# A change to a kernel

A Trainium2 kernel in raw Bass. Each change is traced through the code before it is run; then its result is given, and at the end why.

## The inputs

From the reference program:

~~~python
kernel_name = 'mk_decoder_postln_d2_seqx_r8_f0a696'
~~~

The reference program's inputs, by name, type and shape:

~~~text
x: float32 [2, 256, 256]
ctx_2048: float32 [2, 512, 256]
mask_BxS2_bk0: bool [2, 512]
L0_attn_W_qkv: float32 [768, 256]
L0_attn_W_out: float32 [256, 256]
L0_ffn_gate_w: float32 [8, 256]
L0_ffn_W: float32 [256, 256]
L0_ffn_atoms: float32 [64, 2048]
L0_ffn_expert_atom_weights: float32 [8, 64]
L0_ffn_importance: float32 [8, 2048]
L0_ffn_mask_idx: int32 [2048]
L1_attn_Wq: float32 [256, 256]
L1_attn_Wk: float32 [256, 256]
L1_attn_Wv: float32 [256, 256]
L1_attn_Wo: float32 [256, 256]
L1_xattn_Wq: float32 [256, 256]
L1_xattn_bq: float32 [256]
L1_xattn_Wkv: float32 [256, 512]
L1_xattn_bkv: float32 [512]
L1_xattn_Wp: float32 [256, 256]
L1_xattn_bp: float32 [256]
L1_ffn_w_gate: float32 [256, 64]
L1_ffn_w_shared_up: float32 [256, 128]
L1_ffn_w_shared_down: float32 [64, 256]
L1_ffn_w_up: float32 [64, 256, 64]
L1_ffn_w_down: float32 [64, 32, 256]
~~~

## The kernel

This version passes the check below. Parts that the changes do not touch are left out, as marked.

~~~python
import math
from contextlib import ExitStack
import numpy as np
import concourse.bass as bass
from concourse import mybir
from concourse.alu_op_type import AluOpType as ALU
ACT = mybir.ActivationFunctionType
AX = mybir.AxisListType
F32 = mybir.dt.float32
BF16 = mybir.dt.bfloat16
I32 = mybir.dt.int32
I16 = mybir.dt.int16
U32 = mybir.dt.uint32
U8 = mybir.dt.uint8
P = 128
B, S, D = 2, 256, 256
N = B * S
TT = N // P
DC = D // P
M = 512
MT = M // P
KT = B * MT
# ... lines 23 to 27 left out
HU = 4
UC = P // (HU * DH1)
HX, DHX = 16, 16
PAIR = 2 * DHX
KW = 64
E1, HE, HS, TOPK, CAP = 64, 32, 64, 6, 128
# ... lines 34 to 36 left out
LOWEST = -3.0e38
# ... lines 38 to 43 left out
NORM_AT = 11
def build(nc, t, out):
    with ExitStack() as ctx:
        def sb(name, shape, dt=F32):
            return ctx.enter_context(nc.sbuf_tensor(name, shape, dt))
        sems = {}
        def sem(name):
            if name not in sems:
                sems[name] = ctx.enter_context(nc.semaphore(name))
            return sems[name]
        ps = ctx.enter_context(nc.psum_tensor("ps", [P, 8 * 512], F32))
        def bank(k, n=1):
            return ps[:, 512 * k:512 * (k + n)]
        x_tok = [sb("x_even", [P, TT, D]), sb("x_odd", [P, TT, D])]
        xT = [sb("xT_even", [P, DC, N]), sb("xT_odd", [P, DC, N])]
        res = sb("res", [P, TT, D])
# ... lines 60 to 66 left out
        ctxT = sb("ctxT", [P, DC, B * M])
        ctx_tok = sb("ctx_tok", [P, KT, D])
        mask_u8 = sb("mask_u8", [P, B, M], U8)
        mask_add = sb("mask_add", [P, B, M])
        valid = sb("valid", [P, B])
# ... lines 72 to 79 left out
        wpx = sb("wpx", [P, DC, D])
# ... lines 81 to 84 left out
        w_router1 = sb("w_router1", [P, DC, E1])
        w_su = sb("w_su", [P, DC, 2 * HS])
        w_sd = sb("w_sd", [HS, D])
        ident = sb("ident", [P, P])
# ... lines 89 to 104 left out
        def carve(where, at, shape, dt=F32, rows=P):
            words = math.prod(shape) * mybir.dt.size(dt) // 4
            assert at + words <= area[where].shape[1], (where, at, shape)
            v = area[where][0:rows, at:at + words]
            if dt != F32:
                v = v.bitcast(dt)
            if len(shape) == 2:
                v = v.rearrange("p (a b) -> p a b", a=shape[0])
            if len(shape) == 3:
                v = v.rearrange("p (a b c) -> p a b c", a=shape[0], b=shape[1])
            return v
# ... lines 116 to 129 left out
        s2 = carve("a", 8 * N, [TT, M])
        p2 = carve("a", 0, [TT, M])
        pT2 = carve("a", 4 * M, [TT, MT, P])
# ... lines 133 to 161 left out
        vTx = carve("a", 13 * N, [DC, B * M])
        kx = carve("a", 17 * N, [KT, D])
# ... lines 164 to 167 left out
        vr = carve("a", 10 * N, [B * M])
        ivT = carve("a", 22 * N, [DC, B * M], BF16)
        kTx = carve("b", 0, [HX // 2, B * M], BF16)
        px = carve("b", 8 * N, [PX, B * M], I16)
        ivh = carve("b", 14 * N, [KT * HX, PAIR], BF16)
        qstack = carve("a", 0, [TT, HX * KW], BF16)
# ... lines 174 to 188 stand in the diff
        gate1T = carve("b", 0, [N], rows=E1)
        silu = carve("b", N, [2, N])
        gated = carve("b", 3 * N, [2, N])
        hidden = carve("b", 5 * N, [2, N])
        shared = carve("b", 7 * N, [N], rows=HS)
        score1 = carve("b", 8 * N, [TT, E1])
        hot = carve("b", 8 * N + TT * E1, [TOPK, E1])
        picked = carve("b", 8 * N + TT * E1 + TOPK * E1, [TT, E1])
        picked_b = carve("b", 8 * N + 2 * TT * E1 + TOPK * E1, [TT, E1], BF16)
        gate1 = carve("b", 8 * N + 3 * TT * E1 + TOPK * E1, [TT, E1])
        base = 8 * N + 4 * TT * E1 + TOPK * E1
        gate1S, gate1L = carve("b", base, [N], BF16), carve("b", base + N // 2, [N], BF16, rows=E1)
        silu_shared = carve("b", base + N, [N], rows=HS)
        top1, idx1, idx1f = tiny([TT, 8]), tiny([TT, 8], U32), tiny([TT, 8])
        sum1, rsum1 = tiny([TT]), tiny([TT])
        def proj(i):
# ... lines 205 to 210 stand in the diff
            by_act = by_scalar(u)
            eng.wait_ge(sem("pTx_act" if by_act else "pTx_dve"), sum(by_scalar(k) == by_act for k in range(u + 1)))
        def unit_s1(u):
            return bank(2 * (u % 2), 2).rearrange("p (b j k) -> p b j k", b=2, j=HU)
        def unit_p1(u):
# ... lines 216 to 227 left out
        def _(sp):
            def load(name, dst, src, of=None):
                sp.dma_start(dst, src).then_inc(sem("in_" + (of or name)), 16)
# ... lines 231 to 243 left out
            load("x", x_tok[0][:], t["x"].rearrange("(i p) d -> p i d", p=P))
# ... lines 245 to 253 left out
            load("wpx", wpx[:], t["wpx"].rearrange(two, p=P), of="stage5")
            load("bqx", bqx[:], t["bqx"], of="stage5")
            load("bpx", bpx[:], t["bpx"], of="stage5")
            load("w_router1", w_router1[:], t["w_router1"].rearrange(two, p=P), of="stage6")
            load("w_su", w_su[:], t["w_su"].rearrange(two, p=P), of="stage6")
            load("w_sd", w_sd[:], t["w_sd"], of="stage6")
            if STAGES >= 6:
                sp.wait_ge(sem("qTx_ps"), HX // 2)
                load("w_up", w_up.rearrange("p c k h -> p (c k h)"), t["w_up"])
                sp.wait_ge(sem("px_ready"), TT * HX)
                sp.wait_ge(sem("ox_ps"), TT * HX)
                load("w_down", w_down, t["w_down"].rearrange("(g p) d -> p g d", p=P))
            for i in range(TT):
                sp.wait_ge(sem(f"x_ready{STAGES}"), i + 1)
                sp.dma_start(out[i * P:(i + 1) * P, :], x_tok[STAGES % 2][:, i, :]).then_inc(sem("out_done"), 16)
            sp.wait_ge(sem("out_done"), 16 * TT)
        @block.gpsimd
        def _(pool):
            link = linker(pool, "pool_chain")
            def select(buf, pattern, base, mult, op, fill):
                return pool.affine_select(out=buf, in_=buf, compare_op=op, fill=fill, base=base,
                                          pattern=pattern, channel_multiplier=mult)
# ... lines 276 to 278 left out
            link(pool.memset(ident[:], 0.0))
            pool.memset(keep_state[:, S:S + 1], 0.0)
            link(select(ident[:], [[-1, P]], 0, 1, ALU.not_equal, 1.0))
# ... lines 282 to 290 left out
            pool.memset(pair_rows[:], 1.0)
# ... lines 292 to 301 left out
            link(select(pair_rows[:], [[1, D]], 0, -DHX, ALU.is_ge, 0.0))
            link(select(pair_rows[:], [[-1, D]], DHX - 1, DHX, ALU.is_ge, 0.0))
            for half in (spread[0:E1, :], spread[E1:2 * E1, :]):
                link(select(half, [[1, NG * P]], 0, -HE, ALU.is_ge, 0.0))
                link(select(half, [[-1, NG * P]], HE - 1, HE, ALU.is_ge, 0.0))
            pool.sem_inc(sem("const_ready"), 1)
            def linear_numerator(c):
# ... lines 309 to 311 left out
                pool.tensor_tensor(out=num, in0=phi_q, in1=kv_sum, op=ALU.mult).then_inc(sem("num_ready"), 1)
            def inverse_deviation(n, i):
                pool.wait_ge(sem("var_ready"), nth(n, i))
                link(pool.tensor_scalar(var_eps[:, i:i + 1], meanvar[:, i, 1:2], EPS_LN, None, ALU.add))
                pool.tensor_tensor(out=rstd[:, i:i + 1], in0=var_eps[:, i:i + 1], in1=minus_half[:, i:i + 1],
                                   op=ALU.pow).then_inc(sem("rstd_ready"), 1)
# ... lines 318 to 323 left out
            def stack_keys(k):
# ... lines 325 to 328 left out
                rest = kres[:, s, :].rearrange("p (h d) -> p h d", h=HX)
                part = kstack[:, s, :].rearrange("p (h w) -> p h w", h=HX)
                scale = ksc[:, k, :].unsqueeze(2).broadcast_to([P, HX, DHX])
                pool.tensor_tensor(out=z, in0=r, in1=scale, op=ALU.mult).then_inc(sem("ks_ready"), 1)
# ... lines 333 to 336 left out
                link(pool.tensor_tensor(out=rest, in0=z, in1=part[:, :, 0:DHX], op=ALU.subtract))
                link(pool.tensor_copy(part[:, :, DHX:2 * DHX], rest))
                pool.tensor_tensor(out=part[:, :, 2 * DHX:3 * DHX], in0=rest, in1=part[:, :, DHX:2 * DHX],
                                   op=ALU.subtract).then_inc(sem("kstack_ready"), 1)
            for n in range(1, STAGES + 1):
                if n == 3:
                    pool.wait_ge(sem("x_ready2"), TT)
                    link(pool.memset(kstack, 0.0))
                    for k in range(KT):
                        stack_keys(k)
                if n == 5:
                    pool.wait_ge(sem("x_ready4"), TT)
                    pool.memset(qTx, 0.0).then_inc(sem("qTx_cleared"), 1)
                    pool.wait_ge(sem("in_stage5"), 4 * 16)
                    pool.wait_ge(sem("xT_ps"), nth(4, TT - 1))
                    pool.tensor_tensor(out=x_tok[0][:], in0=x_tok[0][:], in1=bpx[:].unsqueeze(1).broadcast_to([P, TT, D]),
                                       op=ALU.add).then_inc(sem("bias_added"), 1)
                    for u in range(TT * HX):
# ... lines 355 to 363 stand in the diff
                    pool.memset(v1, 0.0).then_inc(sem("v1_cleared"), 1)
                    pool.memset(ivh, 0.0).then_inc(sem("ivh_cleared"), 1)
        @block.scalar
        def _(act):
            link = linker(act, "act_chain")
# ... lines 369 to 371 left out
            act.activation(mix, mix, ACT.Exp, bias=mix_z[:, 0:1], accum_out=mix_z[:, 1:2]).then_inc(sem("mixexp_ready"), 1)
# ... lines 373 to 380 left out
            act.activation(mixT, bank(7)[0:NA, 0:E0], ACT.Copy).then_inc(sem("mixT_ready"), 1)
            act.wait_ge(sem("in_keys"), 3 * 16)
            for v in range(DC * B):
                c, half = divmod(v, B)
                act.wait_ge(sem("vTx_ps"), v + 1)
                act.activation(vTx[:, c, half * M:(half + 1) * M], bank(6 + v % 2), ACT.Identity,
                               bias=bvx[:, c:c + 1]).then_inc(sem("vTx_ready"), 1)
            for k in range(KT):
                act.wait_ge(sem("kx_ps"), k + 1)
                act.activation(kx[:, k, :], bank(k % 2)[:, 0:D], ACT.Copy).then_inc(sem("kx_out"), 1)
            def to_xT(n):
                for i in range(TT):
                    act.wait_ge(sem("xT_ps"), nth(n, i))
                    slot = bank(4 + i % 2)[:, 0:D].rearrange("p (c t) -> p c t", c=DC)
                    act.activation(xT[n % 2][:, :, i * P:(i + 1) * P], slot, ACT.Copy).then_inc(sem(f"xT_ready{n}"), 1)
            def stage2():
                for i in range(TT):
                    act.wait_ge(sem("nb2_ready"), i + 1)
                    act.activation(p2[:, i, :], s2[:, i, :], ACT.Exp, bias=nb2[:, i:i + 1], scale=1.0 / 16,
                                   accum_out=z2[:, i:i + 1]).then_inc(sem("p2_ready"), 1)
# ... lines 401 to 403 left out
            def evac2(i):
                act.wait_ge(sem("pT2_ps"), i + 1)
                act.activation(pT2[:, i].rearrange("p k q -> p (k q)"), bank(4 + i % 2), ACT.Copy).then_inc(sem("pT2_ready"), 1)
            def stage3():
                act.wait_ge(sem("xT_ready2"), TT)
                act.activation(x_parts[0], xT[0][:], ACT.Copy).then_inc(sem("x_high_ready"), 1)
# ... lines 410 to 412 left out
                act.activation(gate0T, bank(0)[0:E0, :], ACT.Copy).then_inc(sem("gate0T_ready"), 1)
                for j in range(SJ + 2):
                    if j < SJ:
# ... lines 416 to 418 left out
                        act.activation(vals[:, j % 2, :], bank(3 + j % 2 * 2), ACT.Copy).then_inc(sem("vals_ready"), 1)
                    if j - 2 >= TURN_AT and j % 2 == TURN_AT % 2:
                        k = (j - 2 - TURN_AT) // 2
                        act.wait_ge(sem("kTx_ps"), k + 1)
                        act.activation(kTx[:, :, k * P:(k + 1) * P], bank(4).bitcast(BF16).rearrange("p (c t) -> p c t", c=HX // 2),
                                       ACT.Copy).then_inc(sem("kTx_ready"), 1)
            def stage4():
                for c in range(DC):
                    act.wait_ge(sem("qk1_ps"), 2 * c + 2)
                    act.wait_ge(sem("head_sel_ready"), 1)
                    for j in range(HU):
                        a = act.activation(kT1[:, c, j, :], bank(2 * c + 1), ACT.Copy, scale=head_sel[:, j:j + 1])
                    a.then_inc(sem("kT1_ready"), 1)
                for u in range(TT * H1 // HU):
                    i, g = divmod(u, H1 // HU)
# ... lines 434 to 437 left out
                    for j in range(HU):
                        a = act.activation(unit_p1(u)[:, j, 0:nk, :], s1[u % 2][:, j, 0:nk * P].rearrange("p (b k) -> p b k", b=nk),
                                           ACT.Exp, bias=nmx1[:, u % 2, j:j + 1], scale=-1.0,
                                           accum_out=z1[:, i, HU * g + j:HU * g + j + 1])
                    a.then_inc(sem("p1_ready"), 1)
            def stage5():
                act.wait_ge(sem("q_rounded"), 1)
                act.activation(qstack.rearrange("p i (h w) -> p (i h) w", w=KW)[:, :, 3 * DHX:KW],
                               qx.rearrange("p i (h d) -> p (i h) d", d=DHX), ACT.Copy).then_inc(sem("qstack_filled"), 1)
                act.wait_ge(sem("qTx_cleared"), 1)
                for c in range(HX // 2):
# ... lines 449 to 486 stand in the diff
                def silu_of(g):
                    act.wait_ge(sem("up_ps"), g + 1)
                    if g >= 2:
                        act.wait_ge(sem("hidden_ready"), g - 1)
                    act.activation(silu[:, g % 2, :], bank(g % 2), ACT.Silu).then_inc(sem("silu_ready"), 1)
# ... lines 492 to 494 left out
                act.activation(gate1T, bank(5)[0:E1, :], ACT.Copy).then_inc(sem("gate1T_ready"), 1)
# ... lines 496 to 506 left out
        def _(pe):
            def dense(dst, lhsT, rhs, start=True, stop=True, **kw):
                for c in range(DC):
                    mm = pe.matmul(dst, lhsT(c), rhs(c), start=start and c == 0, stop=stop and c == DC - 1, **kw)
                return mm
            pe.wait_ge(sem("in_xT"), 16)
            pe.wait_ge(sem("in_w_qkv0"), 16)
            for c in range(DC):
                for k, m in enumerate((1, 2, 0)):
                    mm = dense(bank(3 * c + k), lambda d: w_qkv0[:, d, D * m + P * c:D * m + P * (c + 1)],
# ... lines 517 to 520 left out
            pe.transpose(bank(7)[0:NA, 0:E0], mix, ident[0:E0, 0:E0]).then_inc(sem("mixT_ps"), 1)
            pe.wait_ge(sem("in_ctxT"), 16)
            pe.wait_ge(sem("in_keys"), 3 * 16)
            for v in range(DC * B):
                c, half = divmod(v, B)
# ... lines 526 to 529 left out
                dense(bank(6 + v % 2), lambda d: wkvx[:, d, D + c * P:D + (c + 1) * P],
                      lambda d: ctxT[:, d, half * M:(half + 1) * M]).then_inc(sem("vTx_ps"), 1)
            pe.wait_ge(sem("exp_ready"), 1)
            pe.wait_ge(sem("phi_ready"), 1)
            def keys(k):
                if k >= 2:
                    pe.wait_ge(sem("kx_out"), k - 1)
                dense(bank(k % 2)[:, 0:D], lambda d: ctxT[:, d, k * P:(k + 1) * P], lambda d: wkvx[:, d, 0:D]).then_inc(sem("kx_ps"), 1)
            for k in range(KT):
                keys(k)
            pe.wait_ge(sem("vTx_ready"), DC * B)
            pe.wait_ge(sem("lin_ready"), DC)
            pe.wait_ge(sem("in_w_out0"), 16)
            for i in range(TT):
                dense(proj(i), lambda c: lin[:, c, i * P:(i + 1) * P], lambda c: w_out0[:, c, :]).then_inc(sem("proj1"), 1)
# ... lines 545 to 549 left out
            def transpose_x(n):
                for i in range(TT):
                    pe.wait_ge(sem(f"x_ready{n}"), i + 1)
                    if n == 3 and i == 0:
                        pe.wait_ge(sem("kTx_ready"), KT)
                    if i >= 2:
                        pe.wait_ge(sem(f"xT_ready{n}"), i - 1)
                    for c in range(DC):
                        mm = pe.transpose(bank(4 + i % 2)[:, c * P:(c + 1) * P], x_tok[n % 2][:, i, c * P:(c + 1) * P], ident[:])
# ... lines 559 to 561 left out
            def stage2():
                pe.wait_ge(sem("in_ctxT"), 16)
                for i in range(TT):
                    b = i // (TT // B)
                    pe.wait_ge(sem("kx_out"), KT)
                    pe.wait_ge(sem("xT_ready1"), i + 1)
                    dense(bank(i), tile_of(1, i), lambda c: ctxT[:, c, b * M:(b + 1) * M]).then_inc(sem("s2_ps"), 1)
                pe.wait_ge(sem("in_ctx"), 16)
                pe.wait_ge(sem("xT_ready1"), TT)
                for i in range(TT + 1):
                    if i < TT:
# ... lines 573 to 575 left out
                        for k in range(MT):
                            mm = pe.transpose(bank(4 + i % 2)[:, k * P:(k + 1) * P], p2[:, i, k * P:(k + 1) * P], ident[:])
# ... lines 578 to 580 left out
                    if i:
                        b = (i - 1) // (TT // B)
# ... lines 583 to 643 left out
            def stage4():
                pe.wait_ge(sem("in_stage4"), 4 * 16)
                pe.wait_ge(sem("xT_ready3"), TT)
                for c in range(DC):
                    for k, w in ((0, wq1), (1, wk1)):
                        dense(bank(2 * c + k), lambda d: w[:, d, c * P:(c + 1) * P], lambda d: xT[1][:, d, :]).then_inc(sem("qk1_ps"), 1)
                for i in range(TT):
                    dense(bank(4 + i // 2)[:, D * (i % 2):D * (i % 2) + D], tile_of(3, i), lambda d: wv1[:, d, :]).then_inc(sem("v1_ps"), 1)
                for c in range(DC):
                    for k in range(KT):
# ... lines 654 to 656 left out
                def scores(u):
                    i, g8 = divmod(u, H1 // HU)
# ... lines 659 to 661 left out
                    for b in range(nk):
                        kt = i - nk + 1 + b
                        dst = unit_s1(u)[:, b]
                        mm = pe.matmul(dst, qT1[:, g8, i * P:(i + 1) * P], kT1[:, g8 // UC, :, kt * P:(kt + 1) * P], start=True, stop=True)
                    mm.then_inc(sem("s1_ps"), 1)
                def turn(u):
                    i, g8 = divmod(u, H1 // HU)
# ... lines 669 to 672 left out
                    for j in range(HU):
                        for b in range(nk):
                            at = (2 * j + b) * P
                            mm = pe.transpose(bank(4, 2)[:, at:at + P], unit_p1(u)[:, j, b, :], ident[:])
                    mm.then_inc(sem("pT1_ps"), 1)
                def apply(u):
                    i, g8 = divmod(u, H1 // HU)
                    nk = 1 + i % 2
                    pe.wait_ge(sem("pT1_ready"), u + 1)
                    if g8 == 0 and u:
                        pe.wait_ge(sem("sums1_out"), i)
                    if u == 0:
                        pe.wait_ge(sem("ivtok_ready"), DC)
                    g = g8 % UC
                    dst = bank(6)[g * HU * DH1:(g + 1) * HU * DH1, g8 // UC * P:(g8 // UC + 1) * P]
                    for j in range(HU):
                        for b in range(nk):
                            kt = i - nk + 1 + b
                            mm = pe.matmul(dst, v1[:, (kt * (H1 // HU) + g8) * HU + j, :], unit_pT1(u)[:, j, b, :],
                                           start=j == 0 and b == 0, stop=j == HU - 1 and b == nk - 1)
                    mm.then_inc(sem("o1_ps"), 1)
                def turn_z(i):
                    pe.wait_ge(sem("rz1_ready"), i + 1)
                    if i:
                        pe.wait_ge(sem("res4_ready"), i)
                    pe.transpose(bank(7)[0:H1, 0:P], rz1[:, i, :], ident[:]).then_inc(sem("rzT1_ps"), 1)
                def spread_z(i):
                    pe.wait_ge(sem("rzT1_ready"), i + 1)
                    for c in range(DC):
                        mm = pe.matmul(bank(7)[:, (1 + c) * P:(2 + c) * P], head_rows[:, c * P:(c + 1) * P], rzT1,
                                       start=True, stop=True)
                    mm.then_inc(sem("zf1_ps"), 1)
                def project(i):
                    pe.wait_ge(sem("att1_ready"), i + 1)
                    dense(bank(7)[:, 0:D], lambda c: attT1[:, i % 2, c, :], lambda c: wo1[:, c, :]).then_inc(sem("proj4"), 1)
# ... lines 708 to 713 left out
                for u in range(units + 1):
# ... lines 715 to 718 left out
                    if u % per == 1 and u > per:
                        turn_z(u // per - 1)
                    if u % per == 2 and u > per:
                        spread_z(u // per - 1)
                    if u % per == 4 and u > per:
                        project(u // per - 1)
                    if u:
                        apply(u - 1)
                turn_z(TT - 1)
                spread_z(TT - 1)
                project(TT - 1)
            def stage5():
                pe.wait_ge(sem("in_stage5"), 4 * 16)
                pe.wait_ge(sem("xT_ready4"), TT)
                for i in range(TT):
                    dense(bank(i // 2)[:, D * (i % 2):D * (i % 2) + D], tile_of(4, i), lambda d: wqx[:, d, :]).then_inc(sem("qx_ps"), 1)
# ... lines 735 to 742 left out
                                          qstack[:, i, c * P:(c + 1) * P], ident_b[:])
                    mm.then_inc(sem("qTx_ps"), 1)
                pe.wait_ge(sem("qTx_even"), HX // 2)
                pe.wait_ge(sem("qTx_odd"), HX // 2)
                pe.wait_ge(sem("kTx_ready"), KT)
# ... lines 748 to 754 stand in the diff
                        mm = pe.matmul(bank(2 * (u % 2) + half), qTx[:, h // 2, h % 2, i * P:(i + 1) * P],
                                       kTx[:, h // 2, half * 512:(half + 1) * 512], start=True, stop=True)
                    mm.then_inc(sem("sx_ps"), 1)
                def turn(u):
                    pe.wait_ge(sem("px_ready"), u + 1)
                    if u >= 2:
                        pTx_ready(pe, u - 2)
                    for k in range(KT):
# ... lines 763 to 790 stand in the diff
                for u in range(units + 1):
                    if u + 3 < units:
# ... lines 793 to 811 stand in the diff
                    pe.wait_ge(sem("xT_ready5"), i + 1)
                    mm = dense(bank(7)[:, E1 * i:E1 * (i + 1)], tile_of(5, i), lambda c: w_router1[:, c, :])
                mm.then_inc(sem("score1_ps"), 1)
                def up(g):
                    if g >= 2:
# ... lines 817 to 819 left out
                    dense(bank(g % 2), lambda c: w_up[:, c, 0, rows], xs)
                    dense(bank(2 + g % 2), lambda c: w_up[:, c, 1, rows], xs).then_inc(sem("up_ps"), 1)
                def spread_gates(g):
                    rows = slice(g * P, (g + 1) * P)
                    pe.matmul(bank(4 + g % 2), spread[:, rows], gate1S, start=True, stop=False)
                    pe.matmul(bank(4 + g % 2), spread[0:E1, rows], gate1L, start=False, stop=True).then_inc(sem("spread_even" if g % 2 == 0 else "spread_odd"), 1)
# ... lines 826 to 829 left out
                for i in range(TT):
                    for k in range(i + 1):
                        mm = pe.matmul(bank(6)[:, E1 * i:E1 * (i + 1)], (tri_b if k == i else ones_b)[:], picked_b[:, k, :],
# ... lines 833 to 835 left out
                for i in range(TT):
                    mm = pe.transpose(bank(5)[0:E1, i * P:(i + 1) * P], gate1[:, i, :], ident[:])
# ... lines 838 to 848 left out
                dense(bank(5), lambda c: w_su[:, c, :], lambda c: xT[1][:, c, :]).then_inc(sem("shared_ps"), 1)
# ... lines 850 to 873 left out
        def _(dve):
            link = linker(dve, "dve_chain")
            TS, TTN, STT = dve.tensor_scalar, dve.tensor_tensor, dve.scalar_tensor_tensor
# ... lines 877 to 882 left out
            link(dve.reciprocal(mix_z[:, 2:3], mix_z[:, 1:2]))
            TS(mix, mix, mix_z[:, 2:3], None, ALU.mult).then_inc(sem("mix_ready"), 1)
# ... lines 885 to 889 left out
            def mask_rows():
# ... lines 891 to 893 left out
                link(TS(mask_add[:], mask_add[:], -1.0, -16 * MASKED, ALU.add, ALU.mult))
            def weigh_entries():
                dve.wait_ge(sem("imp_ready"), 1)
                for k in range(NS // 512):
                    dve.wait_ge(sem("delta_ps"), k + 1)
                    w = weighted[:, 512 * k:512 * (k + 1)]
                    TTN(out=w, in0=bank(k)[0:E0, :], in1=w, op=ALU.mult).then_inc(sem("weighted_ready"), 1)
            for c in range(DC):
                dve.wait_ge(sem("exp_ready"), 2 * c + 1)
                link(STT(out=phi_k, in0=exp_kq[:, 0, :], scalar=1.0, in1=relu_kq[:, 0, :], op0=ALU.min, op1=ALU.add))
                link(TTN(out=kv, in0=phi_k, in1=bank(3 * c + 1), op=ALU.mult))
                if c:
                    dve.wait_ge(sem("num_ready"), c)
                dve.tensor_tensor_scan(kv_sum, keep_state[:], kv, 0.0, ALU.mult, ALU.add)
                link(dve.tensor_tensor_scan(k_sum, keep_state[:], phi_k, 0.0, ALU.mult, ALU.add))
                dve.wait_ge(sem("exp_ready"), 2 * c + 2)
                STT(out=phi_q, in0=exp_kq[:, 1, :], scalar=1.0, in1=relu_kq[:, 1, :], op0=ALU.min,
                    op1=ALU.add).then_inc(sem("phi_ready"), 1)
                dve.wait_ge(sem("phi_ready"), c + 1)
                dve.sem_inc(sem("sums_ready"), 1)
                link(TTN(out=den, in0=phi_q, in1=k_sum, op=ALU.mult))
                link(TS(den, den, EPS_LIN, None, ALU.add))
                link(dve.reciprocal(den, den))
                dve.wait_ge(sem("num_ready"), c + 1)
                TTN(out=lin[:, c, :], in0=num, in1=den, op=ALU.mult).then_inc(sem("lin_ready"), 1)
            mask_rows()
            def norm_stats(n, i):
                link(dve.bn_stats(stats[:, i, :], res[:, i, :]))
                dve.bn_aggr(meanvar[:, i, :], stats[:, i, :]).then_inc(sem("var_ready"), 1)
            def norm_scale(n, i):
                dve.wait_ge(sem("rstd_ready"), nth(n, i))
                TS(x_tok[n % 2][:, i, :], res[:, i, :], meanvar[:, i, 0:1], rstd[:, i:i + 1],
                   ALU.subtract, ALU.mult).then_inc(sem(f"x_ready{n}"), 1)
# ... lines 927 to 939 left out
            def stage2():
                for i in range(TT):
# ... lines 942 to 944 left out
                    TS(nb2[:, i:i + 1], mx2[:, i:i + 1], -1.0 / 16, None, ALU.mult).then_inc(sem("nb2_ready"), 1)
# ... lines 946 to 952 left out
            def residual(n):
                def add(i):
                    projected(n, i)
                    link(TTN(out=res[:, i, :], in0=proj(i), in1=x_tok[(n - 1) % 2][:, i, :], op=ALU.add))
                return add
            def stage3():
# ... lines 959 to 967 left out
                TTN(out=gap0, in0=top0[:, :, 1], in1=top0[:, :, 0], op=ALU.subtract).then_inc(sem("gap0_ready"), 1)
# ... lines 969 to 978 left out
                TTN(out=gate0, in0=hot0, in1=hot1, op=ALU.add).then_inc(sem("gate0_ready"), 1)
# ... lines 980 to 982 left out
                TTN(out=x_parts[2], in0=x_rest, in1=x_parts[1], op=ALU.subtract).then_inc(sem("x_parts_ready"), 1)
# ... lines 984 to 1000 left out
                def quantise_values(c):
                    dve.wait_ge(sem("vTx_ready"), B * (c + 1))
# ... lines 1003 to 1008 left out
                for j in range(SJ):
# ... lines 1010 to 1012 left out
                    TTN(out=prod[:, j % 2, :], in0=bank(2 if j % 2 else 1), in1=vals[:, j % 2, :],
                        op=ALU.mult).then_inc(sem("prod_ready"), 1)
# ... lines 1015 to 1018 left out
            def stage4():
# ... lines 1020 to 1038 left out
                def maxima(u):
# ... lines 1040 to 1043 left out
                    for j in range(HU):
                        m = dve.tensor_tensor_reduce(s1[u % 2][:, j, 0:nk * P].rearrange("p (b k) -> p b k", b=nk),
                                                     unit_s1(u)[:, 0:nk, j, :], window[:, 2 - nk:2, :], -1.0, -LOWEST,
                                                     ALU.add, ALU.min, nmx1[:, u % 2, j:j + 1])
# ... lines 1048 to 1055 left out
                def invert_z(i):
                    dve.wait_ge(sem("p1_ready"), H1 // HU * (i + 1))
                    dve.reciprocal(rz1[:, i, :], z1[:, i, :]).then_inc(sem("rz1_ready"), 1)
# ... lines 1059 to 1064 left out
                def normalise(i):
                    dve.wait_ge(sem("zf1_ps"), i + 1)
                    dve.wait_ge(sem("sums1_out"), i + 1)
                    a = attT1[:, i % 2].rearrange("p c q -> p (c q)")
                    TTN(out=a, in0=bank(7)[:, P:P + D], in1=a, op=ALU.mult).then_inc(sem("att1_ready"), 1)
                def add(i):
                    dve.wait_ge(sem("proj4"), i + 1)
                    TTN(out=res[:, i, :], in0=bank(7)[:, 0:D], in1=x_tok[1][:, i, :], op=ALU.add).then_inc(sem("res4_ready"), 1)
                    dve.wait_ge(sem("res4_ready"), i + 1)
# ... lines 1074 to 1079 left out
                for c in range(DC):
                    dve.wait_ge(sem("iv_ps"), c + 1)
                    src = bank(6 + c).bitcast(BF16).rearrange("p (k g j d) -> p k g j d", k=KT, j=2, d=DHX)
                    dst = ivh.rearrange("p (k c g j) (l d) -> p k c g j l d", k=KT, c=DC, j=2, l=2)
                    for j in range(2):
                        v = dve.tensor_copy(dst[:, :, c, :, j, j, :], src[:, :, :, j, :])
                    v.then_inc(sem("ivtok_ready"), 1)
                for u in range(units):
# ... lines 1088 to 1092 left out
                    if i >= 0 and u % per == 3:
                        normalise(i)
# ... lines 1095 to 1097 left out
                    if i >= 0 and u % per == 0:
                        invert_z(i)
                    if i >= 0 and u % per == 5:
                        add(i)
                        norm_stats(4, i)
                    if i >= 0 and u % per == 6:
                        norm_scale(4, i)
                invert_z(TT - 1)
                take_sums(TT - 1)
                take_z(TT - 1)
                normalise(TT - 1)
                add(TT - 1)
                norm_stats(4, TT - 1)
                norm_scale(4, TT - 1)
            def stage5():
                dve.wait_ge(sem("in_stage5"), 4 * 16)
                for i in range(0, TT, 2):
                    dve.wait_ge(sem("qx_ps"), i + 2)
                    TTN(out=qx[:, i:i + 2, :], in0=bank(i // 2).rearrange("p (i d) -> p i d", i=2),
                        in1=bqx[:].unsqueeze(1).broadcast_to([P, 2, D]), op=ALU.add).then_inc(sem("qx_ready"), 1)
                dve.wait_ge(sem("qx_ready"), TT // 2)
                scale = DHX ** -0.5
                flat = qx.rearrange("p i d -> p (i d)")
                heads = flat.rearrange("p (h d) -> p h d", d=DHX)
                qam_, qsc_, qrs_ = (z.rearrange("p i h -> p (i h)") for z in (qam, qsc, qrs))
                link(dve.tensor_reduce(qam_, heads, AX.X, ALU.max, apply_absolute_value=True))
                link(TS(qsc_, qam_, scale / 127, 1e-8, ALU.mult, ALU.max))
                link(dve.reciprocal(qrs_, qsc_))
                link(TTN(out=heads, in0=heads, in1=qrs_.unsqueeze(2).broadcast_to([P, TT * HX, DHX]), op=ALU.mult))
                link(TS(flat, flat, scale, ROUND, ALU.mult, ALU.add))
# ... lines 1128 to 1133 left out
                dve.wait_ge(sem("qTx_cleared"), 1)
                for c in range(HX // 2):
                    dve.wait_ge(sem("qTx_ps"), c + 1)
                    dve.tensor_copy(qTx[KW:2 * KW, c, 1, :], bank(6 + c % 2)[KW:2 * KW, 0:N // 2].bitcast(BF16)).then_inc(sem("qTx_odd"), 1)
                def maximum(u):
# ... lines 1139 to 1163 stand in the diff
                maximum(1)
                for u in range(units):
                    if u + 2 < units:
# ... lines 1167 to 1188 stand in the diff
                for i in range(TT):
                    last = dve.max(top1[:, i, :], score1[:, i, :])
                link(last)
                for i in range(TT):
                    last = dve.max_index(idx1[:, i, :], top1[:, i, :], score1[:, i, :])
                link(last)
                link(dve.tensor_copy(idx1f, idx1))
                link(dve.tensor_reduce(sum1, top1[:, :, 0:TOPK], AX.X, ALU.add))
                link(dve.reciprocal(rsum1, sum1))
                for i in range(TT):
                    link(TTN(out=hot, in0=idx1f[:, i, 0:TOPK].unsqueeze(2).broadcast_to([P, TOPK, E1]), in1=ids, op=ALU.is_equal))
                    link(dve.tensor_reduce(picked[:, i, :], hot.rearrange("p k e -> p e k"), AX.X, ALU.add))
                    dve.tensor_copy(picked_b[:, i, :], picked[:, i, :]).then_inc(sem("picked_ready"), 1)
                link(TTN(out=gate1, in0=picked, in1=score1, op=ALU.mult))
                link(TTN(out=gate1, in0=gate1, in1=rsum1.unsqueeze(2).broadcast_to([P, TT, E1]), op=ALU.mult))
                dve.wait_ge(sem("count_ps"), 1)
                flat = gate1.rearrange("p i e -> p (i e)")
                STT(out=flat, in0=bank(6)[:, 0:TT * E1], scalar=float(CAP), in1=flat, op0=ALU.is_le, op1=ALU.mult).then_inc(sem("gate1_ready"), 1)
                dve.wait_ge(sem("gate1T_ready"), 1)
                high, middle = gate1S[0:E1, :], gate1S[E1:2 * E1, :]
                link(dve.tensor_copy(high, gate1T))
                link(TTN(out=gate1T, in0=gate1T, in1=high, op=ALU.subtract))
                link(dve.tensor_copy(middle, gate1T))
                TTN(out=gate1L, in0=gate1T, in1=middle, op=ALU.subtract).then_inc(sem("gate1S_ready"), 1)
                for g in range(NG):
                    s = g % 2
                    dve.wait_ge(sem("silu_ready"), g + 1)
                    link(TTN(out=gated[:, s, :], in0=bank(2 + s), in1=silu[:, s, :], op=ALU.mult))
# ... lines 1217 to 1219 left out
                    TTN(out=hidden[:, s, :], in0=bank(4 + s), in1=gated[:, s, :], op=ALU.mult).then_inc(sem("hidden_ready"), 1)
                    if g == 0:
                        dve.wait_ge(sem("silu_shared_ready"), 1)
                        TTN(out=shared, in0=bank(5)[0:HS, :], in1=silu_shared, op=ALU.mult).then_inc(sem("shared_ready"), 1)
# ... lines 1224 to 1230 left out
def _layout(a):
# ... lines 1232 to 1234 left out
    ctx = a["ctx_2048"].reshape(B * M, D)
    idx = a["L0_ffn_mask_idx"]
    return {
        "x": x, "xT": x.T, "w_qkv0": a["L0_attn_W_qkv"].T, "w_out0": a["L0_attn_W_out"].T,
        "ctx": ctx, "ctxT": ctx.T, "mask": rows(a["mask_BxS2_bk0"], (B, M)),
# ... lines 1240 to 1243 left out
        "wqx": a["L1_xattn_Wq"], "wkvx": a["L1_xattn_Wkv"], "wpx": a["L1_xattn_Wp"],
# ... lines 1245 to 1247 left out
        "w_up": a["L1_ffn_w_up"].reshape(E1, DC, P, 2, HE).transpose(2, 1, 3, 0, 4).reshape(P, -1), "w_down": a["L1_ffn_w_down"].reshape(E1 * HE, D),
    }
def kernel(**inputs):
# ... lines 1251 to 1263 left out
    return r.results[0]["out_0_dram"].reshape(B, S, D)
~~~

## The check

Each version is built for the chip and then run in the instruction-level simulator with its race detector on. The run must end, and the outputs must be finite and agree with the reference within bounds. A version can fail by a data race, a semaphore race, a deadlock, NaN or inf, wrong values, a read of memory that it has not written, or a refusal by the build. The simulator fills memory that was never written with NaN and refuses most reads of bytes that still belong to an earlier tile.

## Change 1, to the kernel above

~~~diff
--- before.py
+++ after.py
@@ -174,15 +174,15 @@
         qTx = carve("b", 18 * N, [HX // 2, 2, N], BF16)
         qx = carve("a", 10 * N, [TT, D])
         pair_rows = sb("pair_rows", [HX, D])
-        rzTx = sb("rzTx", [HX, P])
-        attTx = sb("attTx", [P, 2, DC, P])
+        rzTx = sb("rzTx", [HX, 2 * P])
+        attTx = sb("attTx", [P, DC, 2 * P])
         kam, ksc, krs = tiny([KT, HX]), tiny([KT, HX]), tiny([KT, HX])
         vam, vsc, vrs = tiny([DC]), tiny([DC]), tiny([DC])
         qam, qsc, qrs = tiny([TT, HX]), tiny([TT, HX]), tiny([TT, HX])
         mxx, nbx = tiny([TT * HX]), tiny([TT * HX])
         zx, rzx = tiny([TT, HX]), tiny([TT, HX])
         sx = carve("a", DC * E1 * 2 * HE, [3, B * M])
-        pTx = carve("a", DC * E1 * 2 * HE + 3 * B * M, [2, KT * P], BF16)
+        pTx = [carve("a", DC * E1 * 2 * HE + 3 * B * M, [KT, 2 * P], BF16), carve("b", 26 * N, [KT, 2 * P], BF16)]
         w_up = carve("a", 0, [DC, 2, E1 * HE])
         w_down = carve("a", DC * E1 * 2 * HE, [NG, D])
         spread = sb("spread", [2 * E1, NG * P], BF16)
@@ -205,6 +205,9 @@
             return bank(6 + i // 2)[:, D * (i % 2):D * (i % 2) + D]
         def nth(n, i):
             return TT * (n - 1) + i + 1
+        def unit5(u):
+            b, rest = divmod(u, 2 * HX)
+            return b, rest // 2, rest % 2
         def by_scalar(u):
             return u % SHARE[1] in SHARE[0]
         def pTx_ready(eng, u):
@@ -355,9 +358,11 @@
                         pool.wait_ge(sem("maxx_ready"), u + 1)
                         pool.tensor_scalar(nbx[:, u:u + 1], mxx[:, u:u + 1], -1.0, math.log(255.0),
                                            ALU.mult, ALU.add).then_inc(sem("biasx_ready"), 1)
-                        if u > HX and u % HX == NORM_AT - 1:
-                            inverse_deviation(5, u // HX - 1)
-                for i in range(TT - 1 if n == 5 else 0, TT):
+                        if u - 2 * HX == NORM_AT - 1:
+                            inverse_deviation(5, 0)
+                        if u - 2 * HX == NORM_AT + 1:
+                            inverse_deviation(5, 1)
+                for i in range(TT // 2 if n == 5 else 0, TT):
                     inverse_deviation(n, i)
                 if n == 3 and STAGES > 3:
                     pool.wait_ge(sem("x_ready3"), TT)
@@ -449,38 +454,38 @@
                     act.wait_ge(sem("qTx_ps"), c + 1)
                     act.activation(qTx[0:KW, c, 0, :], bank(6 + c % 2)[0:KW, 0:N // 2].bitcast(BF16), ACT.Copy).then_inc(sem("qTx_even"), 1)
                 for u in range(TT * HX):
-                    i, h = divmod(u, HX)
+                    b, h, t = unit5(u)
                     act.wait_ge(sem("biasx_ready"), u + 1)
                     if u >= PX:
                         act.wait_ge(sem("pTx_ps"), u - PX + 1)
                     act.activation(px[:, u % PX, :], sx[:, u % 3, :], ACT.Exp, bias=nbx[:, u:u + 1],
-                                   accum_out=zx[:, i, h:h + 1]).then_inc(sem("px_ready"), 1)
+                                   accum_out=zx[:, 2 * b + t, h:h + 1]).then_inc(sem("px_ready"), 1)
                     if u and by_scalar(u - 1):
                         evac_px(u - 1)
-                    if h == 1 and i:
-                        evac_sums(i - 1)
-                    if h == 4 and i:
-                        evac_z(i - 1)
+                    if u == 2 * HX + 1:
+                        evac_sums(0)
+                    if u == 2 * HX + 4:
+                        evac_z(0)
                 if by_scalar(TT * HX - 1):
                     evac_px(TT * HX - 1)
-                evac_sums(TT - 1)
-                evac_z(TT - 1)
+                evac_sums(1)
+                evac_z(1)
             def evac_px(u):
                 act.wait_ge(sem("pTx_ps"), u + 1)
-                if u >= 2:
-                    act.wait_ge(sem("ox_ps"), u - 1)
-                act.activation(pTx[:, u % 2, :], bank(4 + u % 2).bitcast(I16), ACT.Copy).then_inc(sem("pTx_act"), 1)
-            def evac_sums(i):
-                act.wait_ge(sem("ox_ps"), HX * (i + 1))
-                if i >= 2:
-                    act.wait_ge(sem("proj5"), i - 1)
+                if u >= 4:
+                    act.wait_ge(sem("ox_ps"), u // 2 - 1)
+                act.activation(pTx[u // 2 % 2][:, :, u % 2 * P:(u % 2 + 1) * P], bank(4 + u % 2).bitcast(I16).rearrange("p (k q) -> p k q", q=P),
+                               ACT.Copy).then_inc(sem("pTx_act"), 1)
+            def evac_sums(b):
+                act.wait_ge(sem("ox_ps"), HX * (b + 1))
+                if b:
+                    act.wait_ge(sem("proj5"), 2 * b)
                 for c in range(DC):
-                    a = act.activation(attTx[:, i % 2, c, :], bank(6 + i % 2)[:, c * P:(c + 1) * P], ACT.Copy,
-                                       scale=vsc[:, c:c + 1])
+                    a = act.activation(attTx[:, c, :], bank(6 + b)[:, 2 * c * P:2 * (c + 1) * P], ACT.Copy, scale=vsc[:, c:c + 1])
                 a.then_inc(sem("sumsx_out"), 1)
-            def evac_z(i):
-                act.wait_ge(sem("rzTx_ps"), i + 1)
-                act.activation(rzTx[:], bank(6 + i % 2)[0:HX, 0:P], ACT.Copy).then_inc(sem("rzTx_ready"), 1)
+            def evac_z(b):
+                act.wait_ge(sem("rzTx_ps"), b + 1)
+                act.activation(rzTx[:], bank(6 + b)[0:HX, 0:2 * P], ACT.Copy).then_inc(sem("rzTx_ready"), 1)
             def stage6():
                 act.wait_ge(sem("score1_ps"), 1)
                 act.activation(score1.rearrange("p i e -> p (i e)"), bank(7)[:, 0:TT * E1], ACT.Sigmoid).then_inc(sem("score1_ready"), 1)
@@ -748,7 +753,8 @@
                 pe.wait_ge(sem("qx_ready"), TT // 2)
                 units = TT * HX
                 def scores(u):
-                    i, h = divmod(u, HX)
+                    b, h, t = unit5(u)
+                    i = 2 * b + t
                     if u >= 2:
                         pe.wait_ge(sem("maxx_ready"), u - 1)
                     for half in range(2):
@@ -763,28 +769,33 @@
                         mm = pe.transpose(bank(4 + u % 2).bitcast(BF16)[:, k * P:(k + 1) * P],
                                           px[:, u % PX, k * P:(k + 1) * P].bitcast(BF16), ident_b[:])
                     mm.then_inc(sem("pTx_ps"), 1)
-                def apply(u):
-                    i, h = divmod(u, HX)
-                    pTx_ready(pe, u)
+                def apply(m):
+                    b, h, _ = unit5(2 * m)
+                    pTx_ready(pe, 2 * m)
+                    pTx_ready(pe, 2 * m + 1)
                     c, pair = divmod(h // 2, P // PAIR)
-                    dst = bank(6 + i % 2)[pair * PAIR:(pair + 1) * PAIR, c * P:(c + 1) * P]
+                    dst = bank(6 + b)[pair * PAIR:(pair + 1) * PAIR, 2 * c * P:2 * (c + 1) * P]
                     for k in range(KT):
-                        mm = pe.matmul(dst, ivh[:, k * HX + h, :], pTx[:, u % 2, k * P:(k + 1) * P],
+                        mm = pe.matmul(dst, ivh[:, k * HX + h, :], pTx[m % 2][:, k, :],
                                        start=h % 2 == 0 and k == 0, stop=h % 2 == 1 and k == KT - 1)
                     mm.then_inc(sem("ox_ps"), 1)
-                def turn_z(i):
-                    pe.wait_ge(sem("rzx_ready"), i + 1)
-                    pe.wait_ge(sem("sumsx_out"), i + 1)
-                    pe.transpose(bank(6 + i % 2)[0:HX, 0:P], rzx[:, i, :], ident[:]).then_inc(sem("rzTx_ps"), 1)
-                def spread_z(i):
-                    pe.wait_ge(sem("rzTx_ready"), i + 1)
+                def turn_z(b):
+                    pe.wait_ge(sem("rzx_ready"), b + 1)
+                    pe.wait_ge(sem("sumsx_out"), b + 1)
+                    for t in range(2):
+                        mm = pe.transpose(bank(6 + b)[0:HX, t * P:(t + 1) * P], rzx[:, 2 * b + t, :], ident[:])
+                    mm.then_inc(sem("rzTx_ps"), 1)
+                def spread_z(b):
+                    pe.wait_ge(sem("rzTx_ready"), b + 1)
                     for c in range(DC):
-                        mm = pe.matmul(bank(6 + i % 2)[:, D + c * P:D + (c + 1) * P], pair_rows[:, c * P:(c + 1) * P], rzTx[:],
+                        mm = pe.matmul(bank(6 + b)[:, 2 * c * P:2 * (c + 1) * P], pair_rows[:, c * P:(c + 1) * P], rzTx[:],
                                        start=True, stop=True)
                     mm.then_inc(sem("zfx_ps"), 1)
-                def project(i):
-                    pe.wait_ge(sem("attx_ready"), i + 1)
-                    dense(bank(6 + i % 2)[:, 0:D], lambda c: attTx[:, i % 2, c, :], lambda c: wpx[:, c, :]).then_inc(sem("proj5"), 1)
+                def project(b):
+                    pe.wait_ge(sem("attx_ready"), b + 1)
+                    for t in range(2):
+                        dense(bank(6 + b)[:, t * D:(t + 1) * D], lambda c: attTx[:, c, t * P:(t + 1) * P],
+                              lambda c: wpx[:, c, :]).then_inc(sem("proj5"), 1)
                 pe.wait_ge(sem("in_stage5"), 4 * 16)
                 for u in range(3):
                     scores(u)
@@ -793,19 +804,17 @@
                         scores(u + 3)
                     if u < units:
                         turn(u)
-                    if u > HX and u % HX == 3:
-                        turn_z(u // HX - 1)
-                    if u > HX and u % HX == 5:
-                        spread_z(u // HX - 1)
-                    if u > HX and u % HX == 7:
-                        project(u // HX - 1)
-                    if u % HX == 1 and u > 2 * HX:
-                        pe.wait_ge(sem("res5_ready"), u // HX - 1)
-                    if u:
-                        apply(u - 1)
-                turn_z(TT - 1)
-                spread_z(TT - 1)
-                project(TT - 1)
+                    if u == 2 * HX + 3:
+                        turn_z(0)
+                    if u == 2 * HX + 5:
+                        spread_z(0)
+                    if u == 2 * HX + 7:
+                        project(0)
+                    if u and u % 2 == 0:
+                        apply(u // 2 - 1)
+                turn_z(1)
+                spread_z(1)
+                project(1)
             def stage6():
                 pe.wait_ge(sem("in_stage6"), 3 * 16)
                 for i in range(TT):
@@ -1139,25 +1148,28 @@
                     dve.wait_ge(sem("sx_ps"), u + 1)
                     if u >= 3:
                         dve.wait_ge(sem("px_ready"), u - 2)
+                    b, h, t = unit5(u)
                     dve.tensor_tensor_reduce(sx[:, u % 3, :], bank(2 * (u % 2), 2), zero[:].broadcast_to([P, B * M]),
-                                             qsc[:, u // HX, u % HX:u % HX + 1], LOWEST, ALU.add, ALU.max,
+                                             qsc[:, 2 * b + t, h:h + 1], LOWEST, ALU.add, ALU.max,
                                              mxx[:, u:u + 1]).then_inc(sem("maxx_ready"), 1)
                 def evacuate(u):
                     dve.wait_ge(sem("pTx_ps"), u + 1)
-                    if u >= 2:
-                        dve.wait_ge(sem("ox_ps"), u - 1)
-                    dve.tensor_copy(pTx[:, u % 2, :], bank(4 + u % 2).bitcast(I16)).then_inc(sem("pTx_dve"), 1)
-                def invert_z(i):
-                    dve.wait_ge(sem("px_ready"), HX * (i + 1))
-                    dve.reciprocal(rzx[:, i, :], zx[:, i, :]).then_inc(sem("rzx_ready"), 1)
-                def normalise(i):
-                    dve.wait_ge(sem("zfx_ps"), i + 1)
-                    a = attTx[:, i % 2].rearrange("p c q -> p (c q)")
-                    TTN(out=a, in0=bank(6 + i % 2)[:, D:2 * D], in1=a, op=ALU.mult).then_inc(sem("attx_ready"), 1)
+                    if u >= 4:
+                        dve.wait_ge(sem("ox_ps"), u // 2 - 1)
+                    dve.tensor_copy(pTx[u // 2 % 2][:, :, u % 2 * P:(u % 2 + 1) * P],
+                                    bank(4 + u % 2).bitcast(I16).rearrange("p (k q) -> p k q", q=P)).then_inc(sem("pTx_dve"), 1)
+                def invert_z(b):
+                    dve.wait_ge(sem("px_ready"), 2 * HX * (b + 1))
+                    dve.reciprocal(rzx[:, 2 * b:2 * b + 2, :], zx[:, 2 * b:2 * b + 2, :]).then_inc(sem("rzx_ready"), 1)
+                def normalise(b):
+                    dve.wait_ge(sem("zfx_ps"), b + 1)
+                    a = attTx[:].rearrange("p c q -> p (c q)")
+                    TTN(out=a, in0=bank(6 + b), in1=a, op=ALU.mult).then_inc(sem("attx_ready"), 1)
                 def add(i):
                     dve.wait_ge(sem("proj5"), i + 1)
                     dve.wait_ge(sem("bias_added"), 1)
-                    TTN(out=res[:, i, :], in0=bank(6 + i % 2)[:, 0:D], in1=x_tok[0][:, i, :], op=ALU.add).then_inc(sem("res5_ready"), 1)
+                    TTN(out=res[:, i, :], in0=bank(6 + i // 2)[:, i % 2 * D:(i % 2 + 1) * D], in1=x_tok[0][:, i, :],
+                        op=ALU.add).then_inc(sem("res5_ready"), 1)
                     dve.wait_ge(sem("res5_ready"), i + 1)
                 units = TT * HX
                 maximum(0)
@@ -1167,22 +1179,25 @@
                         maximum(u + 2)
                     if not by_scalar(u):
                         evacuate(u)
-                    if u >= HX:
-                        i = u // HX - 1
-                        if u % HX == 1:
-                            invert_z(i)
-                        if u % HX == 6:
-                            normalise(i)
-                        if u % HX == 8:
-                            add(i)
-                            norm_stats(5, i)
-                        if u % HX == NORM_AT:
-                            norm_scale(5, i)
-                invert_z(TT - 1)
-                normalise(TT - 1)
-                add(TT - 1)
-                norm_stats(5, TT - 1)
-                norm_scale(5, TT - 1)
+                    at = u - 2 * HX
+                    if at == 1:
+                        invert_z(0)
+                    if at == 6:
+                        normalise(0)
+                    if at in (8, 10):
+                        add(at // 2 - 4)
+                        norm_stats(5, at // 2 - 4)
+                    if at == NORM_AT:
+                        norm_scale(5, 0)
+                    if at == NORM_AT + 2:
+                        norm_scale(5, 1)
+                invert_z(1)
+                normalise(1)
+                for i in range(2, TT):
+                    add(i)
+                    norm_stats(5, i)
+                for i in range(2, TT):
+                    norm_scale(5, i)
             def stage6():
                 dve.wait_ge(sem("score1_ready"), 1)
                 ids = iota_row[:, 0:E1].unsqueeze(1).broadcast_to([P, TOPK, E1])
~~~

### Trace

1. The hunks, in the diff's order.
 - Carves: `rzTx` becomes [16, 256] and `attTx` [P, 2, 256]. `pTx` becomes a list, one buffer in area "a" and one at `carve("b", 26 * N, ...)`.
 - `unit5(u)` is new and splits u into (batch, head, tile of batch).
 - Pool: `inverse_deviation(5, 0)` and `(5, 1)` move to u = 42 and 44; the tail covers i = 2 and 3.
 - ACT: units follow `unit5`; `evac_px`, `evac_sums` and `evac_z` are per batch. They touch banks 4 to 7 and `ox_ps`, `proj5`, `sumsx_out`, `rzTx_ready`.
 - PE: `scores` is renumbered; `apply(m)`, `turn_z`, `spread_z` and `project` are per pair or per batch; the `res5_ready` wait is removed.
 - DVE: `maximum`, `evacuate`, `invert_z`, `normalise`, `add` and their schedule are rewritten.

2. Space and overlap of `pTx`. With N = 512, KT = 8, P = 128, each buffer is 8·256·2/4 = 1024 words. The "a" buffer starts at 8192 + 3072 = 11264 and ends at 12288, the extent of the old pair. The "b" buffer occupies 13312 to 14336 words. `qTx` starts at 18N and holds 8·2·512·2/4 = 4096 words, so it ends at 26N exactly and does not overlap. Whether area "b" reaches 28N depends on lines that are left out; `carve` would assert otherwise. No fault is shown by the printed lines here.

3. Is every byte of `pTx` written before it is read? Unit u writes half `u % 2` of buffer `u // 2 % 2`. `apply(m)` waits through `pTx_ready` for units 2m and 2m+1, whose counts run separately over ACT and DVE units. Units 0 and 1 fill both halves of buffer 0, units 62 and 63 both halves of buffer 1. Both halves are covered before each read.

4. Reuse of a `pTx` buffer. Unit 4 overwrites buffer 0, last read by `apply(0)`; it waits for `ox_ps` ≥ 4//2 − 1 = 1, which is `apply(0)`. Unit 5 waits for 1 as well, unit 6 for 2, unit 63 for 30, which is `apply(29)`, the last reader of buffer 1. The order holds.

5. Can this new loop stall PE? `apply(m)` runs at u = 2m + 2, after `turn(2m+2)`, which waits only for unit 2m's evacuation. Unit 2m+1's evacuation is issued after `px_ready` of the next unit on ACT, or in the DVE loop; neither requires `apply(m)`. At u = 64 the last call is `apply(31)`. No cycle exists inside the loop.

6. PSUM accumulation in banks 6 and 7. `dst` is 32 partitions by 256 columns, one bank quadrant, opened at even h with k = 0 and closed at odd h with k = 7. Within a quadrant, pair p of c = 0 finishes before c = 1 opens; the Trainium skill's PSUM page says an opening matmul clears bits, not data, over bank × quadrant. Closed sums therefore survive, and 256 columns fit in a bank.

7. The z path. `turn_z(b)` waits `sumsx_out` ≥ b+1, so bank 6+b has been read before columns 0 to 255 are overwritten. `spread_z` waits `rzTx_ready`, so ACT has read those columns. `project` waits `attx_ready`, which follows the read of the whole bank by `normalise`. `evac_sums(1)` waits `proj5` ≥ 2, both projections of batch 0, before reusing `attTx`. The single `attTx` is protected.

8. The removed PE wait on `res5_ready` protected a bank being recycled by later tiles. Now batch 0 uses only bank 6 and batch 1 only bank 7 for sums, so bank 6 is not written again in stage 5 after `project(0)`. The need is gone.

9. The norm order. DVE does `norm_stats(5, 0)` at u = 40 and `norm_scale(5, 0)` at u = 43. Pool reaches `inverse_deviation(5, 0)` after `maxx_ready` ≥ 43, and `maximum(42)` is issued at DVE u = 40. For tile 1, stats come at u = 42, Pool follows its u = 44, and the scale is at u = 45, with `maximum(44)` issued at u = 42. No cycle.

10. Who else waits on counts whose rate changed? `ox_ps` is incremented by `mm.then_inc(sem("ox_ps"), 1)` in `apply` only. Previously `apply(u - 1)` ran for u = 1 to 64, so the final count was 64. Now `if u and u % 2 == 0: apply(u // 2 - 1)` runs for u = 2, 4, …, 64, giving 32. ACT agrees: `evac_sums(1)` waits HX·2 = 32.

11. The SP stream is in no hunk and still reads `sp.wait_ge(sem("px_ready"), TT * HX)` followed by `sp.wait_ge(sem("ox_ps"), TT * HX)`, with TT·HX = 64. `px_ready` still reaches 64, one per unit. `ox_ps` ends at 32. Can something else supply 32 more? No other printed increment names it, and the per-batch waits of step 10 are scaled to 32. So SP passes the first wait and stops at the second for ever.

12. Consequence. Behind that wait in SP's stream are the load of `w_down` and the output loop, `sp.dma_start(out[...])` with its final `out_done` wait. The load has no other issuer in print, and the output DMAs never issue. The block is guarded by `if STAGES >= 6:`; the definition of STAGES is left out, but the code builds a stage 6 with its own weights, whose `w_down` load stands in this block, so the guard holds for a complete kernel.

13. Weighing. The reordered data paths close in steps 3 to 9. The size of area "b" cannot be formed and is only a possible build refusal. The SP wait for 64 against a total of 32 is certain on every schedule, and wrong values cannot appear first because no output is stored. The forecast is a hang with SP parked on `ox_ps`.

Verdict before the run: it deadlocks (chance of passing: 3 in 100).

### Result

The version failed with a data race.

~~~text
PsumBankConflict: PSUM bank conflict (core 0): DVE READ(ps) and the earlier PE WRITE(ps) both use PSUM bank 6, partitions 0-31, and nothing orders them: the earlier instruction is PE instruction #1471 and engine DVE is only synchronized with PE instructions through #1469.
Prior Instruction I-3166 :  PE Matmult out=[dt.float32@ps_set+3328:[[4096, 128], [1, 256]]] in=[dt.float32@wpx_set+256:[[512, 128], [1, 256]], dt.float32@attTx_set+384:[[512, 128], [1, 128]]] start_tensor_calc=False stop_tensor_calc=True tile_size=(128, 128) tile_position=(0, 0)  update:S[proj5]++1
Current Instruction I-4922 : DVE TensorTensor wait:S[bias_added]>=1 out=[dt.float32@res_set:[[1024, 128], [1, 256]]] in=[dt.float32@ps_set+3072:[[4096, 128], [1, 256]], dt.float32@x_even_set:[[1024, 128], [1, 256]]] op=AluOpType.add  update:S[res5_ready]++1
~~~

## Trying a fix

DVE reads ps at 3072, bank 6 columns 0 to 255, in add(0), while PE #1471 writes 3328, the same bank's columns 256 to 511. That matmul is c = 1 of project(0) at t = 1. Each t increments proj5, so add(0), waiting for `i + 1` = 1, is ordered only through #1469, the last matmul of t = 0. The change's two-tile loop in `project` put both tiles in one bank. A read must therefore wait for the whole batch's projection: proj5 at 2, 2, 4, 4. Correcting the count in `add` also covers bank 7 and leaves `evac_sums` its proj5 count. Behind it stands the fault of steps 10 and 11: SP waits for 64 `ox_ps` increments where 32 exist; its wait must become TT * HX // 2.

~~~diff
--- before.py
+++ after.py
@@ -265,5 +265,5 @@
                 load("w_up", w_up.rearrange("p c k h -> p (c k h)"), t["w_up"])
                 sp.wait_ge(sem("px_ready"), TT * HX)
-                sp.wait_ge(sem("ox_ps"), TT * HX)
+                sp.wait_ge(sem("ox_ps"), TT * HX // 2)
                 load("w_down", w_down, t["w_down"].rearrange("(g p) d -> p g d", p=P))
             for i in range(TT):
@@ -1167,5 +1167,5 @@
                     TTN(out=a, in0=bank(6 + b), in1=a, op=ALU.mult).then_inc(sem("attx_ready"), 1)
                 def add(i):
-                    dve.wait_ge(sem("proj5"), i + 1)
+                    dve.wait_ge(sem("proj5"), 2 * (i // 2 + 1))
                     dve.wait_ge(sem("bias_added"), 1)
                     TTN(out=res[:, i, :], in0=bank(6 + i // 2)[:, i % 2 * D:(i % 2 + 1) * D], in1=x_tok[0][:, i, :],
~~~

Both projections of a batch now precede every add from their bank. They need only `attx_ready`, given by `normalise` before the adds, so no cycle arises. SP's wait for 32 is met by apply(31), the last reader of pTx, before `w_down` overwrites the first buffer and sx. The remaining risk is a left-out consumer of a changed count, or a left-out user of area "b" beyond 26N; the printed paths look closed, so passing is likely. Chance of passing: 87 in 100.

The patched version passed the check.

The pass bears out both counts together: no conflict was reported for either batch, and the streams ended; the patched version was not run on a chip, and neither hunk was tested alone. The patch cures and adds no needless wait. It gives up the overlap of a batch's first `add` with its second projection, which the bank rule forbids. One `proj5` increment per batch would also do, with the counts in `add` and `evac_sums` changed. The try's sentence that a read must wait for the whole batch's projection is too strict: PE could instead wait for `res5_ready` to count a batch's first `add` before it writes that batch's second projection.

## Why change 1 failed

The columns are disjoint, so no value is overwritten; the bank decides. The Trainium skill's PSUM page says that two engines on one bank × 32-partition quadrant collide even at disjoint columns. Before the change each `project(i)` made one output and one increment, the next projection used the other bank, and the `res5_ready` wait held back reuse. On a chip an overlap would raise an error, and colliding readers mostly get wrong data. For SP, a wait above a semaphore's final total never ends.

The trace in hindsight. No step visited `add(i)` beyond step 1's mention of it. Step 7 closed the path at `project` and never took up its next reader, `dve.wait_ge(sem("proj5"), i + 1)`. Comparing that count with the two increments per `project(b)` and with `bank(6 + i // 2)` would have shown that 1 covers only half of the projection's writes to bank 6.

Step 8 saw that bank 6 is not written again in stage 5 after `project(0)`, but did not ask whether DVE waits for the whole of it. Step 13's claim that the reordered data paths close in steps 3 to 9 was therefore false: the path from `project` to `add` was open. Step 5 was also inexact in saying that `turn(2m+2)` waits only for unit 2m's evacuation, since it waits for `px_ready` as well; its conclusion that the loop has no cycle stands. Step 1 was wrong to call `evac_px` per batch: it still runs once for each unit that `by_scalar` gives to ACT, and only `evac_sums` and `evac_z` are per batch.

Steps 10 to 12 found a second fault, and the count bears it out. No run showed it as a message: the first run stopped at the race, and the patched version mends both at once. Step 13 ranked it first because it is certain, but `add(0)` stands in the DVE loop at u = 40 of 64, ahead of the end-state stall, so the bank conflict was reported first.

To carry over. When a change puts two separately signalled matmul outputs into one PSUM bank, check that each read by another engine is ordered against every write to that bank × quadrant, not only to the columns it reads, either by the reader's count or by a wait that holds the write back until the read is done; and rank a mid-run race ahead of a stall that shows only when the streams run dry.
